# A change to a kernel

A Trainium2 kernel in raw Bass. Each change is traced through the code before it is run; then its result is given, and at the end why.

## The inputs

The reference program's inputs, by name, type and shape:

~~~text
x: float32 [8, 56, 256]
ctx_512: float32 [8, 1500, 64]
L0_xattn_Wq: float32 [2048, 256]
L0_xattn_w_kc_q: float32 [16, 128, 192]
L0_xattn_w_kc_kv: float32 [16, 128, 64]
L0_xattn_W_qr: float32 [16, 192, 64]
L0_xattn_W_kr: float32 [16, 64, 64]
L0_xattn_Wo: float32 [256, 2048]
L0_ffn_W1: float32 [7, 256, 256]
L0_ffn_Wg: float32 [7, 256, 256]
L0_ffn_W2: float32 [7, 256, 256]
L0_ffn_Ws1: float32 [256, 256]
L0_ffn_Wsg: float32 [256, 256]
L0_ffn_Ws2: float32 [256, 256]
L0_ffn_gate_w: float32 [256, 7]
L0_ffn_gate_b: float32 [7]
L0_ffn_biases: float32 [7]
~~~

## The kernel

This version passes the check below. Parts that the changes do not touch are left out, as marked.

~~~python
from contextlib import ExitStack
import numpy as np
import concourse.bass as bass
from concourse import mybir
F32 = mybir.dt.float32
F16 = mybir.dt.float16
ALU = mybir.AluOpType
ACT = mybir.ActivationFunctionType
X_AXIS = mybir.AxisListType.X
BATCH, SEQ, DM = 8, 56, 256
KEYS, DC = 1500, 64
HEADS, DK, DCQ, RANK = 16, 128, 192, 64
PAIRS = HEADS // 2
TOK = BATCH * SEQ
HALF = PAIRS * SEQ
ROWS = 2 * HALF
KP, KT_N = 125, 12
STEPS = 2 * KT_N
RT = ROWS // 128
MXQ = 3
MXC = KEYS // MXQ
CHUNKS = RT * MXQ
RING = 12
TT, TP = 4, 112
EXPERTS, ROUTED, TOP_K, HID = 8, 7, 3, 256
LN_EPS = 1e-5
TAIL_AFTER = 3
QS = 16.0
WS, HS = 64.0, 16.0
EW = 3 * 2 * HID
W_PARTS = 3
FIRST_ORDER = [0, 4, 1, 5, 2, 6, 3]
POOL_TILES = [0, 1, 2, 4, 6, 8, 10]
DVE_TILES = [t for t in range(KT_N) if t not in POOL_TILES]
POOL_ADDS, DVE_ADDS = 2 * (len(POOL_TILES) - 1), 2 * (len(DVE_TILES) - 1)
def max_chunks_at(k):
    return [c for c in range(CHUNKS) if 3 + c * 17 // CHUNKS == k]
def high_at(c):
    return (7, 9, 12) if c < 7 else (6, 8, 10)
def low_at(c):
    return (9, 21, 23) if c < 7 else (9, 12, 14)
def adds_after(tiles, t, j):
    i = max(tiles.index(t), 1)
    return 2 * (i - 1) + j + 1
def build(nc, x, ctx, wqr, wkr, kcq, wq, kckv, wo, w_exp, gate_w, gate_b, biases, before, cos, sin, out):
    es = ExitStack()
    with es:
        def sb(name, shape, dt=F32):
            return es.enter_context(nc.sbuf_tensor(name, shape, dt))
        def sem(name):
            return es.enter_context(nc.semaphore(name))
# ... lines 52 to 55 left out
        V = [sb(f"V{i}", [KP, KT_N, DC]) for i in range(2)]
        roped = sb("roped", [KP, KT_N, DC])
        rot = sb("rot", [KP, KT_N, DC])
        K_split = sb("K_split", [KP, KT_N, 2 * DC], F16)
        kv = sb("kv", [128, BATCH, KT_N * DC])
        cs = sb("cs", [KP, 2, KT_N * DC])
        W = sb("W", [128, 12288])
        Wq = W[:, 0:4096].rearrange("p (h d) -> p h d", h=HEADS)
        Kcq = W[0:96, 4096:8192].rearrange("p (h c k) -> p h c k", h=HEADS, c=2)
# ... lines 65 to 69 left out
        G = sb("G", [128, 11776])
        Wqr = G[:, 0:1536].rearrange("p (n q) -> p n q", n=PAIRS)
        Wkr = G[:, 1536:2560].rearrange("p (n c) -> p n c", n=PAIRS)
        Kckv = G[:, 2560:3584].rearrange("p (h c) -> p h c", h=HEADS)
# ... lines 74 to 77 left out
        A3 = G[:, 9728:11776].rearrange("p (n c k) -> p n c k", n=PAIRS, c=2)
# ... lines 79 to 93 left out
        VF = sb("VF", [128, PAIRS, DM])
# ... lines 95 to 103 left out
        ident = sb("ident", [128, 128])
# ... lines 105 to 118 left out
        gate = {name: kvf[0:TP, 4100 + 16 * i:4114 + 16 * i].rearrange("p (i e) -> p i e", i=2)
                for i, name in enumerate(("logit", "shifted", "exp", "prob", "biased", "rank", "picked"))}
        gate1 = {name: kvf[0:TP, 4300 + 4 * i:4302 + 4 * i] for i, name in enumerate(("max", "sum", "rsum", "wsum", "rwsum"))}
        weight = kvf[0:TP, 4400:4428].rearrange("p (i e) -> p i e", i=TT)
        above, equal = (kvf[0:TP, 4500 + 100 * i:4598 + 100 * i].rearrange("p (i e f) -> p i e f", i=2, e=ROUTED) for i in range(2))
        banks = [es.enter_context(nc.psum_tensor(f"bank{i}", [128, 512], F32)) for i in range(8)]
        MX, ST, PV, AUX = banks[0:2], banks[2:5], banks[5], banks[6:8]
        in_x, in_fold1, in_fold2, in_wq, in_vfold, in_kv0, in_kvs, in_cs, in_gate, in_experts = (
            sem("in_" + n) for n in ("x", "fold1", "fold2", "wq", "vfold", "kv0", "kvs", "cs", "gate", "experts"))
        consts_ready, clear_ready = sem("consts_ready"), sem("clear_ready")
        pool_seq, dve_seq = sem("pool_seq"), sem("dve_seq")
        var_ready, std_ready, xn_ready, xt_made, xt_act, xt_dve = (
            sem(n) for n in ("var_ready", "std_ready", "xn_ready", "xt_made", "xt_act", "xt_dve"))
        fold_made, fold_act, fold_dve, q_made, q0_hi_ready, q0_lo_ready, q_copied, q_staged, q_lo_staged, q_spread, vf_made, vf_ready = (
            sem(n) for n in ("fold_made", "fold_act", "fold_dve", "q_made", "q0_hi_ready", "q0_lo_ready", "q_copied", "q_staged",
                             "q_lo_staged", "q_spread", "vf_made", "vf_ready"))
        rope_ready, k_hi_ready, k_lo_ready, kt_made, kt_ready, k_hi1_copied, v_copied = (
            sem(n) for n in ("rope_ready", "k_hi_ready", "k_lo_ready", "kt_made", "kt_ready", "k_hi1_copied", "v_copied"))
        mx_made, mx_read, mx_whole, mx16_ready, m_made, m_ready = (
            sem(n) for n in ("mx_made", "mx_read", "mx_whole", "mx16_ready", "m_made", "m_ready"))
        st_made, exp_done, pv_done, ctx_saved, dve_added, pool_added = (
            sem(n) for n in ("st_made", "exp_done", "pv_done", "ctx_saved", "dve_added", "pool_added"))
# ... lines 141 to 147 left out
        def batches(eng, body):
            body(0, 0)
            with eng.Fori(0, 2) as n:
                body(n, 1)
                body(n, 2)
            for b in (5, 6, 7):
                body(0, b)
        def first(n, c):
            return c == 0
        def has_next(n, c):
            return c < 7
        def has_rope(n, c):
            return c < 6
        @block.sync
        def _(sp):
            sp.dma_start(Wqr, wqr).then_inc(in_fold1, 16)
            sp.wait_ge(clear_ready, 1)
            for j in range(2):
                sp.dma_start(Wkr[64 * j:64 * j + 64, :, 64 * j:64 * j + 64], wkr[64 * j:64 * j + 64]).then_inc(in_fold1, 16)
            sp.dma_start(x_sb[:], x.rearrange("(i p) d -> p i d", p=TP)).then_inc(in_x, 16)
            sp.dma_start(Kcq, kcq).then_inc(in_fold2, 16)
            sp.dma_start(kv[0:KP, 0, :], ctx[0].rearrange("(p t) c -> p (t c)", p=KP)).then_inc(in_kv0, 16)
            sp.dma_start(cs[:, 0, :], cos).then_inc(in_cs, 16)
            sp.dma_start(cs[:, 1, :], sin).then_inc(in_cs, 16)
            sp.dma_start(Wq, wq.rearrange("(h k) d -> k h d", k=DK)).then_inc(in_wq, 16)
            sp.dma_start(Kckv, kckv).then_inc(in_vfold, 16)
            sp.dma_start(WoT, wo).then_inc(in_vfold, 16)
            for b in range(1, BATCH):
                sp.dma_start(kv[0:KP, b, :], ctx[b].rearrange("(p t) c -> p (t c)", p=KP)).then_inc(in_kvs, 16)
            sp.dma_start(gw[:], gate_w).then_inc(in_gate, 16)
            sp.dma_start(gb[:], gate_b).then_inc(in_gate, 16)
            sp.dma_start(bi[:], biases).then_inc(in_gate, 16)
            sp.dma_start(bef[:], before).then_inc(in_gate, 16)
            def copy_v(n, c):
                b = 2 * n + c
                sp.wait_ge(rope_ready, b + 1)
                if c >= 2:
                    sp.wait_ge(pv_done, KT_N * (b - 1))
                sp.dma_start(V[c % 2][:], roped[:]).then_inc(v_copied, 16)
            def copy_k(n, c):
                b = 2 * n + c
                sp.wait_ge(kt_ready, 2 * (b + 1))
                sp.dma_start(K_hi1[c % 2][0:64], K_both[c % 2][0:64]).then_inc(k_hi1_copied, 16)
            def load_expert(n, c):
                b = 2 * n + c
                if c >= 1:
                    sp.wait_ge(w_lo_ready, W_PARTS * b)
                sp.dma_start(raw_w, w_exp[bass.ds(b, 1)].rearrange("e p n -> (e p) n")).then_inc(in_experts, 16)
            copy_v(0, 0)
            copy_k(0, 0)
            Qh, Ql = (q[:, ROWS:].rearrange("p (b j n) -> p b j n", b=BATCH - 1, j=2) for q in (Q_hi, Q_lo))
            Sh, Sl = (q[:, HALF:].rearrange("p (b n) -> p b n", b=BATCH - 1) for q in (stage_hi, stage_lo))
            sp.wait_ge(q_staged, PAIRS)
            for j in range(2):
                for to in range(2):
                    sp.dma_start(Qh[64 * to:64 * to + 64, :, j], Sh[64 * j:64 * j + 64]).then_inc(q_spread, 16)
            sp.wait_ge(q_lo_staged, PAIRS)
            for j in range(2):
                sp.dma_start(Ql[0:64, :, j], Sl[64 * j:64 * j + 64]).then_inc(q_spread, 16)
            sp.wait_ge(q_spread, 6 * 16)
            sp.wait_ge(vf_ready, PAIRS)
            def normaliser(n, c):
                b = 2 * n + c
                sp.wait_ge(sum_saved, b + 1)
                for j in range(2):
                    sp.dma_start(sums_thin[64 * j:64 * j + 64, :], sums[64 * j:64 * j + 1, :]).then_inc(sum_thin, 16)
                sp.wait_ge(recip_done, b + 1)
                for j in range(2):
                    sp.dma_start(recip_row[j:j + 1, :], recip_thin[64 * j:64 * j + 64, :]).then_inc(recip_rowed, 16)
                sp.wait_ge(recip_rowed, 32 * (b + 1))
                for j in range(2):
                    sp.dma_start(recip[64 * j:64 * j + 64, :],
                                 recip_row[j:j + 1, :].unsqueeze(1).to_broadcast([1, 64, HALF])).then_inc(recip_wide, 16)
            def body(n, c):
                if has_next(n, c):
                    copy_v(n, c + 1)
                load_expert(n, c)
                if has_next(n, c):
                    copy_k(n, c + 1)
                if not first(n, c):
                    normaliser(n, c - 1)
# ... lines 229 to 235 left out
        def _(pool):
            nc.gpsimd.memset(Wkr, 0.0).then_inc(clear_ready, 1)
            nc.gpsimd.memset(ident[:], 0.0)
            nc.gpsimd.memset(ident16[:], 0.0)
            nc.gpsimd.memset(ones[:], 1.0).then_inc(pool_seq, 1)
            pool.wait_ge(pool_seq, 1)
            for m in (ident, ident16):
                last = nc.gpsimd.affine_select(out=m[:], in_=m[:], compare_op=ALU.not_equal, fill=1.0, base=0,
                                               pattern=[[-1, 128]], channel_multiplier=1)
            last.then_inc(consts_ready, 1)
            pool.wait_ge(consts_ready, 1)
            for i in range(2):
                nc.gpsimd.memset(K_hi1[i][64:128], 0.0)
            nc.gpsimd.memset(Q_lo[64:128, :].bitcast(F32), 0.0).then_inc(clear_ready, 1)
            pool.wait_ge(clear_ready, 2)
            for i in range(2):
                last = nc.gpsimd.memset(K_hi1[i][64:65], -QS)
            last.then_inc(consts_ready, 1)
            pool.wait_ge(consts_ready, 2)
            def rope(n, c):
                b = 2 * n + c
                raw = kvf[0:KP, bass.ds(b * (KT_N * DC), KT_N * DC)].rearrange("p (t c) -> p t c", c=DC)
                cosv, sinv = (cs[:, i, :].rearrange("p (t c) -> p t c", c=DC) for i in range(2))
                if c >= 1:
                    pool.wait_ge(v_copied, 16 * b)
                    pool.wait_ge(k_lo_ready, b)
                nc.gpsimd.tensor_tensor(roped[:], raw, cosv, ALU.mult)
                h = DC // 2
                nc.gpsimd.tensor_tensor(rot[:, :, 0:h], raw[:, :, h:DC], sinv[:, :, 0:h], ALU.mult)
                nc.gpsimd.tensor_tensor(rot[:, :, h:DC], raw[:, :, 0:h], sinv[:, :, h:DC], ALU.mult).then_inc(pool_seq, 1)
                pool.wait_ge(pool_seq, 2 + b)
                nc.gpsimd.tensor_tensor(roped[:], roped[:], rot[:], ALU.add).then_inc(rope_ready, 1)
            def low(n, c):
                b = 2 * n + c
                pool.wait_ge(k_hi_ready, b + 1)
                nc.gpsimd.tensor_tensor(K_split[:, :, DC:2 * DC], roped[:], K_split[:, :, 0:DC], ALU.subtract)\
                    .then_inc(k_lo_ready, 1)
            def add(n, c, i, j):
                b = 2 * n + c
                t = POOL_TILES[i]
                pool.wait_ge(exp_done, STEPS * b + 2 * t + j + 1)
                to = acc_pool[c % 2][:, j, :]
                if i == 1:
                    a = Pr[:, (2 * POOL_TILES[0] + j) % RING, :]
                else:
                    a = to
                    pool.wait_ge(pool_added, POOL_ADDS * b + 2 * (i - 1) + j - 1)
                nc.gpsimd.tensor_tensor(to, a, Pr[:, (2 * t + j) % RING, :], ALU.add).then_inc(pool_added, 1)
            pool.wait_ge(in_cs, 32)
            pool.wait_ge(in_kv0, 16)
            rope(0, 0)
            low(0, 0)
            pool.wait_ge(in_kvs, 16 * (BATCH - 1))
            rope(0, 1)
            for p in range(PAIRS):
                pool.wait_ge(q_staged, p + 1)
                part = slice(SEQ * p, SEQ * p + SEQ)
                hi, lo, q = (v.rearrange("q (b n) -> q b n", b=BATCH)[:, 1:, part] for v in (stage_hi, stage_lo, stage_q))
                nc.gpsimd.tensor_tensor(lo, q, hi, ALU.subtract).then_inc(q_lo_staged, 1)
            low(0, 1)
            def body(n, c):
                for j in range(2):
                    add(n, c, 1, j)
                if has_rope(n, c):
                    rope(n, c + 2)
                for i in range(2, len(POOL_TILES)):
                    if i == len(POOL_TILES) - 1 and has_rope(n, c):
                        low(n, c + 2)
                    for j in range(2):
                        add(n, c, i, j)
            batches(pool, body)
        @block.scalar
        def _(act):
            def copy(to, of, **k):
                return nc.scalar.activation(to, of, ACT.Copy, **k)
            def k_hi(n, c):
                b = 2 * n + c
                act.wait_ge(rope_ready, b + 1)
                if c >= 1:
                    act.wait_ge(kt_made, 2 * b)
                copy(K_split[:, :, 0:DC], roped[:]).then_inc(k_hi_ready, 1)
            def kt(n, c, i):
                b = 2 * n + c
                act.wait_ge(kt_made, 2 * b + i + 1)
                of = AUX[i][:, :].bitcast(F16).rearrange("p (t k) -> p t k", k=128)[:, 0:6, 0:KP]
                copy(K_both[c % 2][:, 6 * i:6 * i + 6, :], of).then_inc(kt_ready, 1)
            def m_row(n, c, j):
                b = 2 * n + c
                act.wait_ge(m_made, 2 * b + j + 1)
                copy(Q_lo[64:65, bass.ds(b * ROWS + j * HALF, HALF)], AUX[j][64:65, 0:HALF]).then_inc(m_ready, 1)
            def w_high(n, c, i):
                b = 2 * n + c
                act.wait_ge(in_experts, 16 * (b + 1))
                part = EW // W_PARTS
                copy(W_hi_flat[:, bass.ds(b * EW + i * part, part)], raw_w[:, i * part:(i + 1) * part], scale=WS)\
                    .then_inc(w_hi_ready, 1)
            def save_ctx(n, c):
                b = 2 * n + c
                act.wait_ge(pv_done, KT_N * (b + 1))
                if c >= 1:
                    act.wait_ge(ctx_ready, b)
                copy(ctx_raw[:], PV[:, 0:HALF]).then_inc(ctx_saved, 1)
            def save_sums(n, c):
                b = 2 * n + c
                act.wait_ge(sum_made, b + 1)
                if c >= 1:
                    act.wait_ge(sum_thin, 32 * b)
                copy(sums[:], AUX[0][:, 0:HALF]).then_inc(sum_saved, 1)
            def norm(g):
                act.wait_ge(var_ready, g + 2)
                nc.scalar.activation(std[:, 2 * g:2 * g + 2], rstd[:, 2 * g:2 * g + 2], ACT.Sqrt).then_inc(std_ready, 1)
            def spread_x(g):
                act.wait_ge(xt_made, TT + g + 1)
                for to in (x_hi, xnT):
                    for i in range(2):
                        last = copy(to[:, :, TP * (2 * g + i):TP * (2 * g + i + 1)],
                                    banks[6][:, 2 * TP * i:2 * TP * (i + 1)].rearrange("p (c n) -> p c n", c=2))
                last.then_inc(xt_act, 1)
            def gate_exp(g):
                act.wait_ge(logits_shifted, g + 1)
                nc.scalar.activation(gate["exp"], gate["shifted"], ACT.Exp).then_inc(gexp_done, 1)
            fold_to = [lambda p: (A1[:, p], banks[p][0:96, 0:256]), lambda p: (A2T[:, p], banks[p][:, 0:128]),
                       lambda p: (A2[:, p], banks[p][:, 0:128]), lambda p: (A3T[:, p], banks[p][:, 0:256]),
                       lambda p: (A3[:, p], banks[p][:, 0:256])]
            for s in range(5):
                for p in range(0, PAIRS, 2):
                    act.wait_ge(fold_made, PAIRS * s + p + 1)
                    to, of = fold_to[s](p)
                    if len(to.shape) == 3:
                        of = of.rearrange("p (c n) -> p c n", c=2)
                    copy(to, of).then_inc(fold_act, 1)
                if s == 0:
                    act.wait_ge(var_ready, 1)
                    nc.scalar.activation(std[:], rstd[:], ACT.Sqrt).then_inc(std_ready, 1)
                    nc.scalar.preload_act_table(ACT.Exp)
                if s == 3:
                    k_hi(0, 0)
                if s == 4:
                    for i in range(2):
                        kt(0, 0, i)
                if s == 2:
                    for i in (0, 2):
                        act.wait_ge(xt_made, i + 1)
                        copy(xnT[:, :, TP * i:TP * i + TP], banks[i][:, 0:2 * TP].rearrange("p (c n) -> p c n", c=2))\
                            .then_inc(xt_act, 1)
            for p in range(PAIRS):
                act.wait_ge(q_made, p + 1)
                of = banks[2 + p % 6]
                for j in range(2):
                    for to in range(2):
                        last = copy(Q_hi[64 * to:64 * to + 64, HALF * j + SEQ * p:HALF * j + SEQ * p + SEQ],
                                    of[64 * j:64 * j + 64, 0:SEQ], scale=QS)
                last.then_inc(q0_hi_ready, 1)
                q, hi = (v.rearrange("q (b n) -> q b n", b=BATCH)[:, :, SEQ * p:SEQ * p + SEQ] for v in (stage_q, stage_hi))
                of = of[:, 0:TOK].rearrange("q (b s) -> q b s", b=BATCH)
                copy(q, of, scale=QS).then_inc(q_copied, 1)
                copy(hi[:, 1:], of[:, 1:], scale=QS).then_inc(q_staged, 1)
            k_hi(0, 1)
            for p in range(PAIRS):
                act.wait_ge(vf_made, p + 1)
                copy(VF[:, p], banks[2 + p % 4][:, 0:DM]).then_inc(vf_ready, 1)
            for j in range(2):
                m_row(0, 0, j)
            def body(n, c):
                b = 2 * n + c
                for k in range(STEPS):
                    act.wait_ge(st_made, STEPS * b + k + 1)
                    if not (first(n, c) and k < RING):
                        bb, kk = (b, k - RING) if k >= RING else (b - 1, k - RING + STEPS)
                        act.wait_ge(pv_done, KT_N * bb + kk // 2 + 1)
                        t, j = kk // 2, kk % 2
                        if t in POOL_TILES:
                            act.wait_ge(pool_added, POOL_ADDS * bb + adds_after(POOL_TILES, t, j))
                        else:
                            act.wait_ge(dve_added, DVE_ADDS * bb + adds_after(DVE_TILES, t, j))
                    nc.scalar.activation(Pr[:, k % RING, :], ST[k % 3][0:KP, 0:HALF], ACT.Exp, scale=1.0 / QS)\
                        .then_inc(exp_done, 1)
                    if k < 2 and has_next(n, c):
                        kt(n, c + 1, k)
                    if k == 2 and not first(n, c):
                        save_ctx(n, c - 1)
                    if k == 7 and not first(n, c):
                        save_sums(n, c - 1)
                    if k in high_at(c):
                        w_high(n, c, high_at(c).index(k))
                    if k == 13 and has_rope(n, c):
                        k_hi(n, c + 2)
                    if k in (21, 22) and has_next(n, c):
                        m_row(n, c + 1, k - 21)
                    if c == 7:
                        if k == 9:
                            norm(0)
                        if k == 14:
                            spread_x(0)
                        if k == 18:
                            gate_exp(0)
# ... lines 432 to 450 left out
        def _(dve):
            chain = [0]
            def link(ins):
                chain[0] += 1
                ins.then_inc(dve_seq, 1)
                dve.wait_ge(dve_seq, chain[0])
            def norm(tiles):
                lo, hi = tiles[0], tiles[-1] + 1
                for i in tiles:
                    last = nc.vector.bn_stats(stats[:, i, :], x_sb[:, i, :])
                link(last)
                for i in tiles:
                    last = nc.vector.bn_aggr(mv[:, i, :], stats[:, i, :])
                link(last)
                nc.vector.tensor_scalar(rstd[:, lo:hi], mv[:, lo:hi, 1], LN_EPS, None, ALU.add).then_inc(var_ready, 1)
            def normalise(tiles, k, xn):
                lo, hi = tiles[0], tiles[-1] + 1
                dve.wait_ge(std_ready, k + 1)
                link(nc.vector.reciprocal(rstd[:, lo:hi], std[:, lo:hi]))
                for i in tiles:
                    last = nc.vector.tensor_scalar(xn[:, i, :], x_sb[:, i, :], mv[:, i, 0:1], rstd[:, i:i + 1],
                                                   ALU.subtract, ALU.mult)
                last.then_inc(xn_ready, 1)
            fold_to = [lambda p: (A1[:, p], banks[p][0:96, 0:256]), lambda p: (A2T[:, p], banks[p][:, 0:128]),
                       lambda p: (A2[:, p], banks[p][:, 0:128]), lambda p: (A3T[:, p], banks[p][:, 0:256]),
                       lambda p: (A3[:, p], banks[p][:, 0:256])]
            for s in range(5):
                for p in range(1, PAIRS, 2):
                    dve.wait_ge(fold_made, PAIRS * s + p + 1)
                    to, of = fold_to[s](p)
                    if len(to.shape) == 3:
                        of = of.rearrange("p (c n) -> p c n", c=2)
                    nc.vector.tensor_copy(to, of).then_inc(fold_dve, 1)
                if s == 0:
                    dve.wait_ge(in_x, 16)
                    norm(range(TT))
                if s == 1:
                    normalise(range(TT), 0, xn1)
                if s == 2:
                    for i in (1, 3):
                        dve.wait_ge(xt_made, i + 1)
                        nc.vector.tensor_copy(xnT[:, :, TP * i:TP * i + TP],
                                              banks[i][:, 0:2 * TP].rearrange("p (c n) -> p c n", c=2)).then_inc(xt_dve, 1)
            def reduce_chunk(n, c, i, of=None):
                b = 2 * n + c
                dve.wait_ge(mx_made, CHUNKS * b + i + 1)
                r, q = divmod(i if of is None else of, MXQ)
                nc.vector.tensor_reduce(mx_part[:, r, q:q + 1], MX[(c + i) % 2][:, 0:MXC],
                                        X_AXIS, ALU.max).then_inc(mx_read, 1)
            def maxima(n, c):
                b = 2 * n + c
                dve.wait_ge(mx_read, CHUNKS * (b + 1))
                nc.vector.tensor_reduce(mx[:], mx_part[:], X_AXIS, ALU.max).then_inc(mx_whole, 1)
                dve.wait_ge(mx_whole, b + 1)
                nc.vector.tensor_scalar(mx16[:], mx[:], 1.0 / QS, None, ALU.mult).then_inc(mx16_ready, 1)
            def add(n, c, t, j):
                b = 2 * n + c
                i = DVE_TILES.index(t)
                if i == 0:
                    return
                dve.wait_ge(exp_done, STEPS * b + 2 * t + j + 1)
                to = acc_dve[c % 2][:, j, :]
                if i == 1:
                    a = Pr[:, (2 * DVE_TILES[0] + j) % RING, :]
                else:
                    a = to
                    dve.wait_ge(dve_added, DVE_ADDS * b + 2 * (i - 1) + j - 1)
                nc.vector.tensor_tensor(to, a, Pr[:, (2 * t + j) % RING, :], ALU.add).then_inc(dve_added, 1)
            def merge(n, c):
                b = 2 * n + c
                dve.wait_ge(pool_added, POOL_ADDS * (b + 1))
                dve.wait_ge(dve_added, DVE_ADDS * (b + 1))
                nc.vector.tensor_tensor(acc_dve[c % 2], acc_dve[c % 2], acc_pool[c % 2], ALU.add).then_inc(sum_merged, 1)
            def w_low(n, c, i):
                b = 2 * n + c
                dve.wait_ge(w_hi_ready, W_PARTS * b + i + 1)
                part = EW // W_PARTS
                at = bass.ds(b * EW + i * part, part)
                nc.vector.scalar_tensor_tensor(W_lo_flat[:, at], raw_w[:, i * part:(i + 1) * part], WS, W_hi_flat[:, at],
                                               ALU.mult, ALU.subtract).then_inc(w_lo_ready, 1)
            def reciprocals(n, c):
                b = 2 * n + c
                dve.wait_ge(sum_thin, 32 * (b + 1))
                nc.vector.reciprocal(recip_thin[:], sums_thin[:]).then_inc(recip_done, 1)
            def context(n, c):
                b = 2 * n + c
                dve.wait_ge(recip_wide, 32 * (b + 1))
                dve.wait_ge(ctx_saved, b + 1)
                at = SEQ * (c % 2)
                nc.vector.tensor_tensor(ctxT[:, :, at:at + SEQ], ctx_raw[:].rearrange("p (h s) -> p h s", h=PAIRS),
                                        recip[:].rearrange("p (h s) -> p h s", h=PAIRS), ALU.mult).then_inc(ctx_ready, 1)
            def residual(tile):
                dve.wait_ge(proj_made, tile + 1)
                at = x_flat[:, bass.ds(tile * DM, DM)]
                nc.vector.tensor_tensor(at, AUX[1][0:TP, 0:DM], at, ALU.add).then_inc(x1_ready, 1)
            def first_rows(i):
                for q in range(MXQ):
                    reduce_chunk(0, 0, MXQ * i + q, MXQ * FIRST_ORDER[i] + q)
# ... lines 549 to 587 left out
            def x_low(g):
                dve.wait_ge(xt_act, 2 + g + 1)
                for i in range(2):
                    part = slice(TP * (2 * g + i), TP * (2 * g + i + 1))
                    last = nc.vector.tensor_tensor(x_lo[:, :, part],
                                                   banks[6][:, 2 * TP * i:2 * TP * (i + 1)].rearrange("p (c n) -> p c n", c=2),
                                                   x_hi[:, :, part], ALU.subtract)
                last.then_inc(x_lo_ready, 1)
# ... lines 596 to 608 left out
            def body(n, c):
                for k in range(STEPS + 2):
                    if has_next(n, c):
                        for i in max_chunks_at(k):
                            reduce_chunk(n, c + 1, i)
                    if k >= 2 and (k - 2) // 2 in DVE_TILES:
                        add(n, c, (k - 2) // 2, k % 2)
                    if k == 10 and not first(n, c):
                        reciprocals(n, c - 1)
                    if k in low_at(c):
                        w_low(n, c, low_at(c).index(k))
                    if k == 15 and not first(n, c):
                        context(n, c - 1)
                    if k == 18 and c % 2 == 0 and not first(n, c):
                        residual(n + c // 2 - 1)
                    if k == 19 and has_next(n, c):
                        maxima(n, c + 1)
                    if c == 7:
                        if k == 6:
                            dve.wait_ge(x1_ready, 2)
                            norm((0, 1))
                        if k == 11:
                            normalise((0, 1), 1, xn2)
                        if k == 16:
                            x_low(0)
                        if k == 20:
                            gating(0)
                merge(n, c)
            batches(dve, body)
            for u in range(2 * EXPERTS):
# ... lines 639 to 645 left out
                nc.vector.tensor_tensor(h_lo[u % 2].rearrange("p c n -> p (c n)"), h_sb,
                                        h_hi[u % 2].rearrange("p c n -> p (c n)"), ALU.subtract).then_inc(h_lo_ready, 1)
                if u >= 1:
                    combine(u - 1)
# ... lines 650 to 660 left out
                    x_low(1)
                    gating(1)
            combine(2 * EXPERTS - 1)
        @block.tensor
        def _(pe):
            def folded(s, p):
                pe.wait_ge(fold_act if p % 2 == 0 else fold_dve, 4 * s + p // 2 + 1)
            pe.wait_ge(consts_ready, 1)
            pe.wait_ge(in_fold1, 48)
            for p in range(PAIRS):
                for c in range(2):
                    last = nc.tensor.matmul(banks[p][0:96, 128 * c:128 * c + 128], Wqr[:, p, 96 * c:96 * c + 96],
                                            Wkr[:, p, :], start=True, stop=True)
                last.then_inc(fold_made, 1)
            pe.wait_ge(in_fold2, 16)
            for p in range(PAIRS):
                folded(0, p)
                for c in range(2):
                    for j in range(2):
                        last = nc.tensor.matmul(banks[p][64 * j:64 * j + 64, 0:128], A1[:, p, c, 64 * j:64 * j + 64],
                                                Kcq[:, p + PAIRS * j, c, :], start=(c == 0), stop=(c == 1))
                last.then_inc(fold_made, 1)
            for p in range(PAIRS):
                folded(1, p)
                nc.tensor.transpose(banks[p][:, 0:128], A2T[:, p, :], ident[:]).then_inc(fold_made, 1)
            pe.wait_ge(xn_ready, 1)
            for i in range(TT):
# ... lines 688 to 706 left out
            def kt(n, c):
                b = 2 * n + c
                pe.wait_ge(k_lo_ready, b + 1)
                for t in range(KT_N):
                    to = AUX[t // 6][:, :].bitcast(F16)[:, 128 * (t % 6):128 * (t % 6) + KP]
                    last = nc.tensor.transpose(to, K_split[:, t, :], ident16[0:KP, 0:KP])
                    if t % 6 == 5:
                        last.then_inc(kt_made, 1)
            def max_chunk(n, c, i, of=None):
                b = 2 * n + c
                if i == 0:
                    pe.wait_ge(kt_ready, 2 * (b + 1))
                if not (c == 0 and i < 2):
                    pe.wait_ge(mx_read, CHUNKS * b + i - 1)
                r, q = divmod(i if of is None else of, MXQ)
                nc.tensor.matmul(MX[(c + i) % 2][:, 0:MXC], Q_hi[:, bass.ds(b * ROWS + 128 * r, 128)],
                                 K_both[c % 2][:, 4 * q:4 * q + 4, :].rearrange("p t k -> p (t k)"),
                                 start=True, stop=True).then_inc(mx_made, 1)
            def m_row(n, c):
                b = 2 * n + c
                pe.wait_ge(mx16_ready, b + 1)
                for j in range(2):
                    for r in range(RT):
                        lo, hi = max(128 * r, HALF * j), min(128 * r + 128, HALF * j + HALF)
                        if lo < hi:
                            last = nc.tensor.matmul(AUX[j][64:65, lo - HALF * j:hi - HALF * j], mx16[:, r:r + 1],
                                                    ident16[:, lo - 128 * r:hi - 128 * r], start=True, stop=True)
                    last.then_inc(m_made, 1)
            def pv(n, c, t):
                b = 2 * n + c
                pe.wait_ge(exp_done, STEPS * b + 2 * t + 2)
                if t == 0:
                    pe.wait_ge(v_copied, 16 * (b + 1))
                    if c >= 1:
                        pe.wait_ge(ctx_saved, b)
                for j in range(2):
                    last = nc.tensor.matmul(PV[64 * j:64 * j + 64, 0:HALF], V[c % 2][:, t, :], Pr[:, (2 * t + j) % RING, :],
                                            start=(t == 0), stop=(t == KT_N - 1))
                last.then_inc(pv_done, 1)
            def row_sums(n, c):
                b = 2 * n + c
                pe.wait_ge(sum_merged, b + 1)
                for j in range(2):
                    last = nc.tensor.matmul(AUX[0][64 * j:64 * j + 64, 0:HALF], ones[0:KP, :], acc_dve[c % 2][:, j, :],
                                            start=True, stop=True)
                last.then_inc(sum_made, 1)
            def project(n, c, parts):
                b = 2 * n + c
                if parts[0] == 0:
                    pe.wait_ge(ctx_ready, b + 1)
                for p in parts:
                    last = nc.tensor.matmul(AUX[1][0:TP, 0:DM], ctxT[:, p, :], VF[:, p, :], start=(p == 0), stop=(p == PAIRS - 1))
                if parts[-1] == PAIRS - 1:
                    last.then_inc(proj_made, 1)
            folded(4, 6)
            folded(4, 7)
            kt(0, 0)
            def first_rows(i, q):
                r = FIRST_ORDER[i]
                if q == 0:
                    heads = range(128 * r // SEQ, (128 * r + 127) // SEQ + 1)
                    pe.wait_ge(q0_hi_ready, max(h % PAIRS for h in heads) + 1)
                max_chunk(0, 0, MXQ * i + q, MXQ * r + q)
            for p in range(PAIRS):
                folded(4, p)
                if p in (4, 5):
                    pe.wait_ge(kt_ready, p - 3)
                if p >= 6:
                    pe.wait_ge(q_staged, p - 5)
                for c in range(2):
                    last = nc.tensor.matmul(banks[2 + p % 6][:, 0:TOK], A3[:, p, c, :], xnT[:, c, :],
                                            start=(c == 0), stop=(c == 1))
                    if p >= 3 and c == 0:
                        first_rows(p - 3, 0)
                last.then_inc(q_made, 1)
                if p >= 3:
                    first_rows(p - 3, 1)
                    first_rows(p - 3, 2)
            pe.wait_ge(in_vfold, 32)
            for p in range(PAIRS):
                if p < 4:
                    pe.wait_ge(q_staged, p + 1 + 6 * (p < 2))
                else:
                    pe.wait_ge(vf_ready, p - 3)
                for j in range(2):
                    last = nc.tensor.matmul(banks[2 + p % 4][64 * j:64 * j + 64, 0:DM], Kckv[:, p + PAIRS * j, :],
                                            WoT[:, p + PAIRS * j, :], start=True, stop=True)
                last.then_inc(vf_made, 1)
                if p >= 2:
                    first_rows(5 + (p - 2) // 3, (p - 2) % 3)
            pe.wait_ge(q_staged, 6)
            m_row(0, 0)
            pe.wait_ge(consts_ready, 2)
            pe.wait_ge(q0_lo_ready, PAIRS)
            pe.wait_ge(vf_ready, PAIRS)
            def transpose_x(g):
                pe.wait_ge(xn_ready, g + 2)
                for i in range(2):
                    for c in range(2):
                        last = nc.tensor.transpose(banks[6][:, TP * (2 * i + c):TP * (2 * i + c) + TP],
                                                   xn2[:, 2 * g + i, 128 * c:128 * c + 128], ident[0:TP, 0:TP])
                last.then_inc(xt_made, 1)
            def gate_logits(g):
                if g == 0:
                    pe.wait_ge(in_gate, 64)
                pe.wait_ge(xt_act, 2 + g + 1)
                pe.wait_ge(x1_ready, 3 + g)
                for i in range(2):
                    for c in range(2):
                        last = nc.tensor.matmul(banks[7][0:TP, 16 * i:16 * i + ROUTED],
                                                xnT[:, c, TP * (2 * g + i):TP * (2 * g + i + 1)], gw[:, c, :],
                                                start=(c == 0), stop=(c == 1))
                last.then_inc(gate_made, 1)
# ... lines 820 to 844 left out
            def body(n, c):
                b = 2 * n + c
                for k in range(STEPS):
                    t, j = divmod(k, 2)
                    rows = bass.ds(b * ROWS + HALF * j, HALF)
                    if k == 0:
                        pe.wait_ge(m_ready, 2 * (b + 1))
                        pe.wait_ge(k_hi1_copied, 16 * (b + 1))
                    if not (first(n, c) and k < 3):
                        pe.wait_ge(exp_done, STEPS * b + k - 2)
                    nc.tensor.matmul(ST[k % 3][0:KP, 0:HALF], K_both[c % 2][:, t, :], Q_hi[:, rows], start=True, stop=False)
                    nc.tensor.matmul(ST[k % 3][0:KP, 0:HALF], K_hi1[c % 2][:, t, :], Q_lo[:, rows], start=False, stop=True)\
                        .then_inc(st_made, 1)
                    if first(n, c) and k == 0:
                        pe.wait_ge(q_spread, 6 * 16)
                    if has_next(n, c):
                        if k == 0:
                            kt(n, c + 1)
                        for i in max_chunks_at(k)[:1]:
                            max_chunk(n, c + 1, i)
                    if k == 1 and not first(n, c):
                        pv(n, c - 1, KT_N - 1)
                    if j == 1 and t >= 1:
                        pv(n, c, t - 1)
                    if has_next(n, c):
                        for i in max_chunks_at(k)[1:]:
                            max_chunk(n, c + 1, i)
                    if k == 6 and not first(n, c):
                        if has_next(n, c):
                            pe.wait_ge(kt_ready, 2 * (b + 2))
                        row_sums(n, c - 1)
                    if k in (16, 17) and c % 2 == 0 and not first(n, c):
                        project(n, c - 1, range(4 * (k - 16), 4 * (k - 15)))
                    if c == 7 and k == 12:
                        pe.wait_ge(sum_saved, 7)
                        transpose_x(0)
                    if c == 7 and k == 17:
                        gate_logits(0)
                    if k == 21 and has_next(n, c):
                        if not first(n, c):
                            pe.wait_ge(sum_saved, b)
                        m_row(n, c + 1)
# ... lines 887 to 905 left out
def rotary_tables():
    inv_freq = np.float32(1.0) / np.float32(10000.0) ** (np.arange(0, DC, 2, dtype=np.float32) / np.float32(DC))
    angle = np.arange(KEYS, dtype=np.float32)[:, None] * inv_freq[None, :]
    sin, cos = (np.repeat(f(angle), 2, axis=-1).astype(np.float32) for f in (np.sin, np.cos))
    sin[:, :DC // 2] *= -1
    return [np.ascontiguousarray(a.reshape(KP, KT_N * DC)) for a in (cos, sin)]
def kernel(**inputs):
# ... lines 913 to 916 left out
    def by_pair(w):
        return lay(w.reshape(2, PAIRS, w.shape[1], w.shape[2]).transpose(0, 2, 1, 3).reshape(2 * w.shape[1], PAIRS, -1))
# ... lines 919 to 940 left out
    args = [nc.dram_tensor(f"in_{n}", v.shape, mybir.dt.from_np(v.dtype), kind="ExternalInput").ap() for n, v in arrays.items()]
    out = nc.dram_tensor("out", (TOK, DM), F32, kind="ExternalOutput").ap()
# ... lines 943 to 946 left out
~~~

## The check

Each version is built for the chip and then run in the instruction-level simulator with its race detector on. The run must end, and the outputs must be finite and agree with the reference within bounds. A version can fail by a data race, a semaphore race, a deadlock, NaN or inf, wrong values, a read of memory that it has not written, or a refusal by the build. The simulator fills memory that was never written with NaN and refuses most reads of bytes that still belong to an earlier tile.

## Change 1, to the kernel above

~~~diff
--- before.py
+++ after.py
@@ -19,11 +19,13 @@
 RT = ROWS // 128
 MXQ = 3
 MXC = KEYS // MXQ
+WARM_UP = 9
 CHUNKS = RT * MXQ
 RING = 12
 TT, TP = 4, 112
 EXPERTS, ROUTED, TOP_K, HID = 8, 7, 3, 256
 LN_EPS = 1e-5
+KT_AFTER = 2
 TAIL_AFTER = 3
 QS = 16.0
 WS, HS = 64.0, 16.0
@@ -123,15 +125,16 @@
         above, equal = (kvf[0:TP, 4500 + 100 * i:4598 + 100 * i].rearrange("p (i e f) -> p i e f", i=2, e=ROUTED) for i in range(2))
         banks = [es.enter_context(nc.psum_tensor(f"bank{i}", [128, 512], F32)) for i in range(8)]
         MX, ST, PV, AUX = banks[0:2], banks[2:5], banks[5], banks[6:8]
-        in_x, in_fold1, in_fold2, in_wq, in_vfold, in_kv0, in_kvs, in_cs, in_gate, in_experts = (
-            sem("in_" + n) for n in ("x", "fold1", "fold2", "wq", "vfold", "kv0", "kvs", "cs", "gate", "experts"))
+        VF_BANKS = [banks[i] for i in (4, 5, 2, 3)]
+        in_x, in_fold1, in_fold2, in_wq, in_vfold, in_kv0, in_kv1, in_kvs, in_cs, in_gate, in_experts = (
+            sem("in_" + n) for n in ("x", "fold1", "fold2", "wq", "vfold", "kv0", "kv1", "kvs", "cs", "gate", "experts"))
         consts_ready, clear_ready = sem("consts_ready"), sem("clear_ready")
         pool_seq, dve_seq = sem("pool_seq"), sem("dve_seq")
         var_ready, std_ready, xn_ready, xt_made, xt_act, xt_dve = (
             sem(n) for n in ("var_ready", "std_ready", "xn_ready", "xt_made", "xt_act", "xt_dve"))
-        fold_made, fold_act, fold_dve, q_made, q0_hi_ready, q0_lo_ready, q_copied, q_staged, q_lo_staged, q_spread, vf_made, vf_ready = (
+        fold_made, fold_act, fold_dve, q_made, q0_hi_ready, q0_lo_ready, q_copied, q_staged, q_lo_staged, q1_spread, q_spread, vf_made, vf_ready = (
             sem(n) for n in ("fold_made", "fold_act", "fold_dve", "q_made", "q0_hi_ready", "q0_lo_ready", "q_copied", "q_staged",
-                             "q_lo_staged", "q_spread", "vf_made", "vf_ready"))
+                             "q_lo_staged", "q1_spread", "q_spread", "vf_made", "vf_ready"))
         rope_ready, k_hi_ready, k_lo_ready, kt_made, kt_ready, k_hi1_copied, v_copied = (
             sem(n) for n in ("rope_ready", "k_hi_ready", "k_lo_ready", "kt_made", "kt_ready", "k_hi1_copied", "v_copied"))
         mx_made, mx_read, mx_whole, mx16_ready, m_made, m_ready = (
@@ -164,15 +167,16 @@
             sp.wait_ge(clear_ready, 1)
             for j in range(2):
                 sp.dma_start(Wkr[64 * j:64 * j + 64, :, 64 * j:64 * j + 64], wkr[64 * j:64 * j + 64]).then_inc(in_fold1, 16)
+            sp.dma_start(Kcq, kcq).then_inc(in_fold2, 16)
             sp.dma_start(x_sb[:], x.rearrange("(i p) d -> p i d", p=TP)).then_inc(in_x, 16)
-            sp.dma_start(Kcq, kcq).then_inc(in_fold2, 16)
+            sp.dma_start(Wq, wq.rearrange("(h k) d -> k h d", k=DK)).then_inc(in_wq, 16)
             sp.dma_start(kv[0:KP, 0, :], ctx[0].rearrange("(p t) c -> p (t c)", p=KP)).then_inc(in_kv0, 16)
             sp.dma_start(cs[:, 0, :], cos).then_inc(in_cs, 16)
             sp.dma_start(cs[:, 1, :], sin).then_inc(in_cs, 16)
-            sp.dma_start(Wq, wq.rearrange("(h k) d -> k h d", k=DK)).then_inc(in_wq, 16)
+            sp.dma_start(kv[0:KP, 1, :], ctx[1].rearrange("(p t) c -> p (t c)", p=KP)).then_inc(in_kv1, 16)
             sp.dma_start(Kckv, kckv).then_inc(in_vfold, 16)
             sp.dma_start(WoT, wo).then_inc(in_vfold, 16)
-            for b in range(1, BATCH):
+            for b in range(2, BATCH):
                 sp.dma_start(kv[0:KP, b, :], ctx[b].rearrange("(p t) c -> p (t c)", p=KP)).then_inc(in_kvs, 16)
             sp.dma_start(gw[:], gate_w).then_inc(in_gate, 16)
             sp.dma_start(gb[:], gate_b).then_inc(in_gate, 16)
@@ -198,12 +202,14 @@
             Qh, Ql = (q[:, ROWS:].rearrange("p (b j n) -> p b j n", b=BATCH - 1, j=2) for q in (Q_hi, Q_lo))
             Sh, Sl = (q[:, HALF:].rearrange("p (b n) -> p b n", b=BATCH - 1) for q in (stage_hi, stage_lo))
             sp.wait_ge(q_staged, PAIRS)
-            for j in range(2):
-                for to in range(2):
-                    sp.dma_start(Qh[64 * to:64 * to + 64, :, j], Sh[64 * j:64 * j + 64]).then_inc(q_spread, 16)
+            for of, spread in ((slice(0, 1), q1_spread), (slice(1, BATCH - 1), q_spread)):
+                for j in range(2):
+                    for to in range(2):
+                        sp.dma_start(Qh[64 * to:64 * to + 64, of, j], Sh[64 * j:64 * j + 64, of]).then_inc(spread, 16)
             sp.wait_ge(q_lo_staged, PAIRS)
             for j in range(2):
                 sp.dma_start(Ql[0:64, :, j], Sl[64 * j:64 * j + 64]).then_inc(q_spread, 16)
+            sp.wait_ge(q1_spread, 4 * 16)
             sp.wait_ge(q_spread, 6 * 16)
             sp.wait_ge(vf_ready, PAIRS)
             def normaliser(n, c):
@@ -256,14 +262,13 @@
                 b = 2 * n + c
                 raw = kvf[0:KP, bass.ds(b * (KT_N * DC), KT_N * DC)].rearrange("p (t c) -> p t c", c=DC)
                 cosv, sinv = (cs[:, i, :].rearrange("p (t c) -> p t c", c=DC) for i in range(2))
-                if c >= 1:
-                    pool.wait_ge(v_copied, 16 * b)
-                    pool.wait_ge(k_lo_ready, b)
+                pool.wait_ge(v_copied, 16 * b)
+                pool.wait_ge(k_lo_ready, b)
                 nc.gpsimd.tensor_tensor(roped[:], raw, cosv, ALU.mult)
                 h = DC // 2
                 nc.gpsimd.tensor_tensor(rot[:, :, 0:h], raw[:, :, h:DC], sinv[:, :, 0:h], ALU.mult)
                 nc.gpsimd.tensor_tensor(rot[:, :, h:DC], raw[:, :, 0:h], sinv[:, :, h:DC], ALU.mult).then_inc(pool_seq, 1)
-                pool.wait_ge(pool_seq, 2 + b)
+                pool.wait_ge(pool_seq, 1 + b)
                 nc.gpsimd.tensor_tensor(roped[:], roped[:], rot[:], ALU.add).then_inc(rope_ready, 1)
             def low(n, c):
                 b = 2 * n + c
@@ -282,10 +287,7 @@
                     pool.wait_ge(pool_added, POOL_ADDS * b + 2 * (i - 1) + j - 1)
                 nc.gpsimd.tensor_tensor(to, a, Pr[:, (2 * t + j) % RING, :], ALU.add).then_inc(pool_added, 1)
             pool.wait_ge(in_cs, 32)
-            pool.wait_ge(in_kv0, 16)
-            rope(0, 0)
-            low(0, 0)
-            pool.wait_ge(in_kvs, 16 * (BATCH - 1))
+            pool.wait_ge(in_kv1, 16)
             rope(0, 1)
             for p in range(PAIRS):
                 pool.wait_ge(q_staged, p + 1)
@@ -293,6 +295,7 @@
                 hi, lo, q = (v.rearrange("q (b n) -> q b n", b=BATCH)[:, 1:, part] for v in (stage_hi, stage_lo, stage_q))
                 nc.gpsimd.tensor_tensor(lo, q, hi, ALU.subtract).then_inc(q_lo_staged, 1)
             low(0, 1)
+            pool.wait_ge(in_kvs, 16 * (BATCH - 2))
             def body(n, c):
                 for j in range(2):
                     add(n, c, 1, j)
@@ -358,7 +361,7 @@
                        lambda p: (A2[:, p], banks[p][:, 0:128]), lambda p: (A3T[:, p], banks[p][:, 0:256]),
                        lambda p: (A3[:, p], banks[p][:, 0:256])]
             for s in range(5):
-                for p in range(0, PAIRS, 2):
+                for p in range(0, PAIRS, 2 if s < 4 else 1):
                     act.wait_ge(fold_made, PAIRS * s + p + 1)
                     to, of = fold_to[s](p)
                     if len(to.shape) == 3:
@@ -368,11 +371,8 @@
                     act.wait_ge(var_ready, 1)
                     nc.scalar.activation(std[:], rstd[:], ACT.Sqrt).then_inc(std_ready, 1)
                     nc.scalar.preload_act_table(ACT.Exp)
-                if s == 3:
+                if s == 4:
                     k_hi(0, 0)
-                if s == 4:
-                    for i in range(2):
-                        kt(0, 0, i)
                 if s == 2:
                     for i in (0, 2):
                         act.wait_ge(xt_made, i + 1)
@@ -390,10 +390,13 @@
                 of = of[:, 0:TOK].rearrange("q (b s) -> q b s", b=BATCH)
                 copy(q, of, scale=QS).then_inc(q_copied, 1)
                 copy(hi[:, 1:], of[:, 1:], scale=QS).then_inc(q_staged, 1)
+                if p == KT_AFTER:
+                    for i in range(2):
+                        kt(0, 0, i)
             k_hi(0, 1)
             for p in range(PAIRS):
                 act.wait_ge(vf_made, p + 1)
-                copy(VF[:, p], banks[2 + p % 4][:, 0:DM]).then_inc(vf_ready, 1)
+                copy(VF[:, p], VF_BANKS[p % 4][:, 0:DM]).then_inc(vf_ready, 1)
             for j in range(2):
                 m_row(0, 0, j)
             def body(n, c):
@@ -473,8 +476,8 @@
                 last.then_inc(xn_ready, 1)
             fold_to = [lambda p: (A1[:, p], banks[p][0:96, 0:256]), lambda p: (A2T[:, p], banks[p][:, 0:128]),
                        lambda p: (A2[:, p], banks[p][:, 0:128]), lambda p: (A3T[:, p], banks[p][:, 0:256]),
-                       lambda p: (A3[:, p], banks[p][:, 0:256])]
-            for s in range(5):
+                       ]
+            for s in range(4):
                 for p in range(1, PAIRS, 2):
                     dve.wait_ge(fold_made, PAIRS * s + p + 1)
                     to, of = fold_to[s](p)
@@ -491,6 +494,16 @@
                         dve.wait_ge(xt_made, i + 1)
                         nc.vector.tensor_copy(xnT[:, :, TP * i:TP * i + TP],
                                               banks[i][:, 0:2 * TP].rearrange("p (c n) -> p c n", c=2)).then_inc(xt_dve, 1)
+            dve.wait_ge(in_cs, 32)
+            dve.wait_ge(in_kv0, 16)
+            raw, cosv, sinv = (v.rearrange("p (t c) -> p t c", c=DC) for v in (kv[0:KP, 0, :], cs[:, 0, :], cs[:, 1, :]))
+            h = DC // 2
+            nc.vector.tensor_tensor(roped[:], raw, cosv, ALU.mult)
+            nc.vector.tensor_tensor(rot[:, :, 0:h], raw[:, :, h:DC], sinv[:, :, 0:h], ALU.mult)
+            link(nc.vector.tensor_tensor(rot[:, :, h:DC], raw[:, :, 0:h], sinv[:, :, h:DC], ALU.mult))
+            nc.vector.tensor_tensor(roped[:], roped[:], rot[:], ALU.add).then_inc(rope_ready, 1)
+            dve.wait_ge(k_hi_ready, 1)
+            nc.vector.tensor_tensor(K_split[:, :, DC:2 * DC], roped[:], K_split[:, :, 0:DC], ALU.subtract).then_inc(k_lo_ready, 1)
             def reduce_chunk(n, c, i, of=None):
                 b = 2 * n + c
                 dve.wait_ge(mx_made, CHUNKS * b + i + 1)
@@ -664,8 +677,13 @@
         @block.tensor
         def _(pe):
             def folded(s, p):
-                pe.wait_ge(fold_act if p % 2 == 0 else fold_dve, 4 * s + p // 2 + 1)
+                if s == 4:
+                    pe.wait_ge(fold_act, 4 * s + p + 1)
+                else:
+                    pe.wait_ge(fold_act if p % 2 == 0 else fold_dve, 4 * s + p // 2 + 1)
             pe.wait_ge(consts_ready, 1)
+            for i in range(WARM_UP):
+                nc.tensor.matmul(banks[7][:, 0:128], ident[:], ident[:], start=True, stop=True)
             pe.wait_ge(in_fold1, 48)
             for p in range(PAIRS):
                 for c in range(2):
@@ -758,9 +776,6 @@
                     last = nc.tensor.matmul(AUX[1][0:TP, 0:DM], ctxT[:, p, :], VF[:, p, :], start=(p == 0), stop=(p == PAIRS - 1))
                 if parts[-1] == PAIRS - 1:
                     last.then_inc(proj_made, 1)
-            folded(4, 6)
-            folded(4, 7)
-            kt(0, 0)
             def first_rows(i, q):
                 r = FIRST_ORDER[i]
                 if q == 0:
@@ -768,7 +783,10 @@
                     pe.wait_ge(q0_hi_ready, max(h % PAIRS for h in heads) + 1)
                 max_chunk(0, 0, MXQ * i + q, MXQ * r + q)
             for p in range(PAIRS):
-                folded(4, p)
+                folded(4, min(p + 2, PAIRS - 1))
+                if p == KT_AFTER + 1:
+                    folded(4, PAIRS - 1)
+                    kt(0, 0)
                 if p in (4, 5):
                     pe.wait_ge(kt_ready, p - 3)
                 if p >= 6:
@@ -785,15 +803,15 @@
             pe.wait_ge(in_vfold, 32)
             for p in range(PAIRS):
                 if p < 4:
-                    pe.wait_ge(q_staged, p + 1 + 6 * (p < 2))
+                    pe.wait_ge(q_staged, (3, 4, 7, 8)[p])
                 else:
                     pe.wait_ge(vf_ready, p - 3)
                 for j in range(2):
-                    last = nc.tensor.matmul(banks[2 + p % 4][64 * j:64 * j + 64, 0:DM], Kckv[:, p + PAIRS * j, :],
+                    last = nc.tensor.matmul(VF_BANKS[p % 4][64 * j:64 * j + 64, 0:DM], Kckv[:, p + PAIRS * j, :],
                                             WoT[:, p + PAIRS * j, :], start=True, stop=True)
                 last.then_inc(vf_made, 1)
-                if p >= 2:
-                    first_rows(5 + (p - 2) // 3, (p - 2) % 3)
+                if p < 6:
+                    first_rows(5 + p // 3, p % 3)
             pe.wait_ge(q_staged, 6)
             m_row(0, 0)
             pe.wait_ge(consts_ready, 2)
@@ -855,7 +873,9 @@
                     nc.tensor.matmul(ST[k % 3][0:KP, 0:HALF], K_both[c % 2][:, t, :], Q_hi[:, rows], start=True, stop=False)
                     nc.tensor.matmul(ST[k % 3][0:KP, 0:HALF], K_hi1[c % 2][:, t, :], Q_lo[:, rows], start=False, stop=True)\
                         .then_inc(st_made, 1)
-                    if first(n, c) and k == 0:
+                    if first(n, c) and k == 3:
+                        pe.wait_ge(q1_spread, 4 * 16)
+                    if first(n, c) and k == STEPS - 1:
                         pe.wait_ge(q_spread, 6 * 16)
                     if has_next(n, c):
                         if k == 0:
~~~

### Trace

1. Hunks, in order.
 - Constants `WARM_UP = 9` and `KT_AFTER = 2`.
 - `VF_BANKS` = banks 4, 5, 2, 3; new semaphores `in_kv1`, `q1_spread`.
 - SP loads reordered; batch 1 of `kv` gets `in_kv1`, the other six stay on `in_kvs`.
 - `Qh` spread split in two: batch 1 on `q1_spread`, batches 2 to 7 on `q_spread`.
 - Pool `rope` loses its `c >= 1` guard, and its `pool_seq` target becomes `1 + b`. `rope(0, 0)` and `low(0, 0)` leave Pool; the `in_kvs` wait moves down.
 - ACT takes every fold of stage 4; `k_hi(0, 0)` moves to s == 4; `kt(0, 0, i)` follows p == 2 of the q loop; VF copies use `VF_BANKS`.
 - DVE loses stage 4 and gains batch 0's rope and low half.
 - PE: `folded` for s == 4, warm-up matmuls into bank 7, `kt(0, 0)` at p == 3, VF banks and waits, earlier `first_rows`, later spread waits.

2. Warm-up. `ident` is complete at `consts_ready` 1, which PE has just waited for. Nine matmuls write bank 7, columns 0:128, and nobody reads them. Fold 0 of p = 7 later writes bank 7 on the same engine with `start=True`; the Trainium skill's TensorE page says matmuls start and complete in program order. Closed.

3. Loads. SP issues all of these without a wait between them after `clear_ready`, so the reorder removes no ordering. Counts: batches 2 to 7 give 6 * 16 = 96, and the wait is `16 * (BATCH - 2)` = 96. It stands before the body, whose first rope is batch 2. `rope(0, 1)` reads slot 1 only, after `in_kv1` 16. Closed.

4. `pool_seq`. The `ones` memset makes it 1. `rope(0, 1)` raises it to 2 and waits `1 + 1` = 2; batch 2 raises to 3 and waits 3; batch 7 gives 8 and 8. The target agrees now that batch 0 no longer increments it.

5. Batch 0's rope on DVE. It waits `in_cs` 32 and `in_kv0` 16. `roped` and `rot` are first written here. The `link` on the third product covers the earlier ones, as VectorE is strict FIFO, before the add. The low half reads `roped`, `K_split[:, :, 0:DC]` after `k_hi_ready` 1, which ACT raises only after `rope_ready` 1. All operands start at partition 0 in SBUF and `K_split` is F16, so they are legal for VectorE.

6. Can Pool overwrite `roped` or `rot` too early? `rope(0, 1)` waits `v_copied` 16 (SP's copy of `roped`) and `k_lo_ready` 1 (DVE's last read, itself after ACT's). Both readers are covered.

7. Two engines now increment `rope_ready` and `k_lo_ready`. Can a wait be met by the wrong one? Pool's `rope_ready` increment follows `v_copied` 16 and `k_lo_ready` 1, hence follows both waits for 1 on SP and ACT. Pool's `k_lo_ready` increment follows `k_hi_ready` 2, which follows `kt_made` 2, hence PE's wait for 1. The increments are ordered.

8. Which waits left with Pool's `low(0, 0)`? It used to order the Pool memset of `Q_lo[64:128]` before PE's `kt` and so before ACT's `m_row(0, 0, j)`, which writes `Q_lo[64:65]`. Now ACT runs `k_hi(0, 1)` before `m_row`, waiting `rope_ready` 2, which Pool raises after waiting `clear_ready` 2. Closed by that line. `K_hi1`'s row 64 is covered by PE's `consts_ready` 2.

9. Fold counts. ACT makes 4 per stage for s = 0..3, total 16, then 8. `folded(4, p)` waits 16 + p + 1: p = 0 gives 17, p = 7 gives 24. DVE stops at 16, and PE asks `fold_dve` at most 4 * 3 + 4 = 16. DVE's `xnT` copies precede its stage 3 folds; stage 4's production lines are left out.

10. q banks. Projection p writes bank `2 + p % 6`. p = 0 needs fold 2 copied out: `folded(4, 2)`. p = 3 needs bank 5: `folded(4, 5)`; p = 5 needs bank 7: `folded(4, 7)`. p = 6, 7 reuse banks 2, 3 after `q_staged` 1, 2. `kt(0, 0)` writes banks 6, 7 at p = 3 after `folded(4, 7)`; p = 4 and 5 wait `kt_ready` 1 and 2. Closed.

11. Does this order hang? PE makes q 0, 1, 2, then `kt(0, 0)` waits `k_lo_ready` 1: DVE needs `k_hi_ready` from ACT, which comes after stage 4 and before ACT's q loop. ACT does q 0..2, then waits `kt_made`, which PE raises without asking more of ACT. PE's `first_rows(0, 0)` then wants `q0_hi_ready` 3 (heads 0 to 2) and `kt_ready` 2: both are given. p = 4 wants heads 9..11, so 4, from q_made 4. p = 7 wants 7, with q_made 7. No cycle. The DVE rows between are partly left out and not guessed at.

12. VF banks. p = 0: bank 4 last held q 2, `q_staged` 3. p = 1: bank 5 held q 3, 4. p = 2: bank 2 held q 0 and 6, 7. p = 3: bank 3 held q 1 and 7, 8. p = 4..7 wait `vf_ready` 1..4. ACT reads the same list. The skill's PSUM page warns that two engines on one bank and quadrant collide; these waits keep them apart. `first_rows` gives chunks 15..17 at p = 0..2 and 18..20 at p = 3..5, all 21; `q0_hi_ready` 8 is reachable since q_made is 8.

13. Spreads. `q1_spread` gets 4 * 16 = 64; `q_spread` gets 4 + 2 DMAs, 96. `Qh[..., 0:1, j]` and `Sh[..., 0:1]` are both 64 x 1 x 448. Who reads batch 1's `Q_hi` first? `max_chunks_at(3)` holds chunks 0 and 1, and the `k == 3` wait stands before them. The last chunk falls at k = 19, still batch 1. Batch 1's `Q_lo` is read in the next body, after the k = 23 wait for 96. ACT's `m_row` writes row 64, outside the DMA's rows 0:64.

14. Did the early `q_spread` wait shelter other writes of body 0, should a buffer alias the staging area? `w_high` waits `in_experts`, and SP loads experts only after waiting both spreads. `acc_pool` and `acc_dve` formerly followed PE's wait and now do not; their addresses are on left-out lines, so this remains a small unknown.

15. Semaphores grow by two, SBUF by nothing. The riskiest new access is Pool's `rope(0, 1)` over DVE's `roped`, closed by `pool.wait_ge(k_lo_ready, b)` with `v_copied`; next is batch 1's `Q_hi` read, closed by the `k == 3` wait. No fault follows from the printed lines; the forecast is a pass, with a data race as the remaining risk.

Verdict before the run: it passes the check (chance of passing: 85 in 100).

### Result

The version passed the check.

## Why change 1 passed

A near version failed with a data race:

~~~text
PsumBankConflict: PSUM bank conflict (core 0): PE WRITE(bank2) and the earlier Activation READ(bank2) both use PSUM bank 2, partitions 0-31, and nothing orders them: the earlier instruction is Activation instruction #22 and engine PE is only synchronized with Activation instructions through #20.
Prior Instruction I-707 : ACT Activation wait:S[fold_made]>=35 out=[dt.float32@G_set+10240:[[11776, 128], [1, 256]]] in=[dt.float32@bank2_set:[[512, 128], [1, 256]], 0, 1, 0] func=ActivationFunctionType.Copy  update:S[fold_act]++1
[cut]
~~~

From that version to this one:

~~~diff
--- before.py
+++ after.py
@@ -784,8 +784,7 @@
                 max_chunk(0, 0, MXQ * i + q, MXQ * r + q)
             for p in range(PAIRS):
-                folded(4, p)
+                folded(4, min(p + 2, PAIRS - 1))
                 if p == KT_AFTER + 1:
-                    folded(4, 6)
-                    folded(4, 7)
+                    folded(4, PAIRS - 1)
                     kt(0, 0)
                 if p in (4, 5):
~~~

The easiest place to break is the first q projection. For p = 0 the PE writes `banks[2 + p % 6]`, bank 2, while ACT still has to copy fold 4, p = 2 out of that bank. The version waits `folded(4, min(p + 2, PAIRS - 1))`, so `fold_act` 19 at p = 0: 16 earlier folds plus three of stage 4. Projection p uses the bank of fold p + 2 up to p = 5, and p = 6, 7 reuse banks 2 and 3 behind `q_staged` 1 and 2.

The near version waits `folded(4, p)`, only 17 at p = 0. Its message names an ACT read waiting `fold_made` 35 = 32 + 2 + 1, with output column 10240 = 9728 + 2 * 256: fold 2, in bank 2. PE is synchronized through #20, the read is #22, consistent with fold 0 being the last one waited for. The PE instruction is cut off; likely the p = 0 projection.

The kernel before change 1 also had `folded(4, p)`, but `folded(4, 6)` and `folded(4, 7)` stood before the loop and covered all folds. In the near version they come at p == 3, too late.

The deciding rule is in the skill's PSUM page and the message: two engines on one bank and quadrant must be ordered. A chip run of either version: not run.

The trace in hindsight. The forecast was right. Step 10 decided it: it paired p = 0 with `folded(4, 2)` and p = 5 with `folded(4, 7)`, the very wait whose absence fails in the near version. Step 14 left open whether accumulators alias the staging area, on left-out lines; the pass shows no race reported there in the simulator, and settles nothing about the chip. Step 9 also left stage 4's production unprinted.

To carry over. When a blanket wait moves into a loop whose trips write banks at an offset from the ones just drained, match each trip's wait to the bank it writes, not only to the operand it reads.
